# Softmax reciprocal sums spread across partitions by a DMA round trip through DRAM instead of TensorE transposes and a PSUM bank

A Trainium2 kernel in raw Bass, reviewed for correctness before it was run.

## The reference

~~~python
import numpy as np
import jax
import jax.numpy as jnp
def _softmax(x, axis=-1):
    return jax.nn.softmax(x, axis=axis)
def _gelu(x):
    return jax.nn.gelu(x, approximate=True)
def _silu(x):
    return jax.nn.silu(x)
def _sigmoid(x):
    return jax.nn.sigmoid(x)
def _layernorm(x, axis=-1, eps=1e-05):
    m = jnp.mean(x, axis=axis, keepdims=True)
    v = jnp.var(x, axis=axis, keepdims=True)
    return (x - m) / jnp.sqrt(v + eps)
def _scatter_add(tgt, idx, src, axis=0):
    return tgt.at[idx].add(src)
def _segment_sum(src, seg, n):
    return jax.ops.segment_sum(src, seg, n)
kernel_name = 'mk_adaln_d1_jaxref_r8_badde6'
def setup_inputs(seed: int=0):
    np.random.seed(seed)
    _w = jnp.asarray
    def _L0_attn_setup():
        import math
        import jax, jax.numpy as jnp
        import numpy as np
        B, S, H = (1, 256, 256)
        NH = 16
        DN = 128
        DR = 64
        DV = 128
        QL = 192
        KL = 64
        EPS = 1e-06
        ROPE_BASE = 10000.0
        def _rmsnorm(x, gamma, eps=EPS):
            return x * gamma * jax.lax.rsqrt(jnp.mean(x * x, axis=-1, keepdims=True) + eps)
        def _rope_tables(seq_len, dim, dtype):
            inv_freq = 1.0 / ROPE_BASE ** (jnp.arange(0, dim, 2, dtype=jnp.float32) / dim)
            ang = jnp.arange(seq_len, dtype=jnp.float32)[:, None] * inv_freq
            cos = jnp.concatenate([jnp.cos(ang)] * 2, axis=-1).astype(dtype)
            sin = jnp.concatenate([jnp.sin(ang)] * 2, axis=-1).astype(dtype)
            return (cos[None, :, None, :], sin[None, :, None, :])
        def _rotate_half(x):
            h = x.shape[-1] // 2
            return jnp.concatenate([-x[..., h:], x[..., :h]], axis=-1)
        key = jax.random.key(seed)
        ks = jax.random.split(key, 6)
        w = 0.02
        return {'hidden': jax.random.normal(ks[0], (B, S, H), jnp.float32), 'w_kv_a': jax.random.normal(ks[1], (H, QL + KL + DR), jnp.float32) * w, 'q_a_gamma': jnp.ones((QL,), jnp.float32), 'w_qb': jax.random.normal(ks[2], (QL, NH * (DN + DR)), jnp.float32) * w, 'kv_a_gamma': jnp.ones((KL,), jnp.float32), 'w_kvb': jax.random.normal(ks[3], (KL, NH * (DN + DV)), jnp.float32) * w, 'w_o': jax.random.normal(ks[4], (NH * DV, H), jnp.float32) * w}
    _L0_attn_in = _L0_attn_setup()
    def _L0_ffn_setup():
        import jax, jax.numpy as jnp
        import numpy as np
        B, S, H = (1, 256, 256)
        E, K, I = (16, 4, 176)
        IS = 352
        CAP = 128
        key = jax.random.key(seed)
        ks = jax.random.split(key, 8)
        sc = 0.02
        return {'hidden_states': jax.random.normal(ks[0], (B, S, H), jnp.float32), 'gate_w': jax.random.normal(ks[1], (E, H), jnp.float32) * sc, 'w_gate': jax.random.normal(ks[2], (E, H, I), jnp.float32) * sc, 'w_up': jax.random.normal(ks[3], (E, H, I), jnp.float32) * sc, 'w_down': jax.random.normal(ks[4], (E, I, H), jnp.float32) * sc, 'sw_gate': jax.random.normal(ks[5], (H, IS), jnp.float32) * sc, 'sw_up': jax.random.normal(ks[6], (H, IS), jnp.float32) * sc, 'sw_down': jax.random.normal(ks[7], (IS, H), jnp.float32) * sc}
    _L0_ffn_in = _L0_ffn_setup()
    _L0_c = _w((lambda *s: np.random.randn(*s).astype(np.float32) * 0.05)(8, 256))
    _L0_wmod = _w((lambda *s: np.random.randn(*s).astype(np.float32) * 0.05)(256, 6 * 256) * 256 ** (-0.5))
    _d = {'L0_attn_hidden': _L0_attn_in['hidden'], 'L0_attn_w_kv_a': _L0_attn_in['w_kv_a'], 'L0_attn_q_a_gamma': _L0_attn_in['q_a_gamma'], 'L0_attn_w_qb': _L0_attn_in['w_qb'], 'L0_attn_kv_a_gamma': _L0_attn_in['kv_a_gamma'], 'L0_attn_w_kvb': _L0_attn_in['w_kvb'], 'L0_attn_w_o': _L0_attn_in['w_o'], 'L0_ffn_gate_w': _L0_ffn_in['gate_w'], 'L0_ffn_w_gate': _L0_ffn_in['w_gate'], 'L0_ffn_w_up': _L0_ffn_in['w_up'], 'L0_ffn_w_down': _L0_ffn_in['w_down'], 'L0_ffn_sw_gate': _L0_ffn_in['sw_gate'], 'L0_ffn_sw_up': _L0_ffn_in['sw_up'], 'L0_ffn_sw_down': _L0_ffn_in['sw_down'], 'L0_c': _L0_c, 'L0_wmod': _L0_wmod}
    _x0 = _d['L0_attn_hidden']
    _d['L0_attn_hidden'] = jax.random.normal(jax.random.fold_in(jax.random.key(seed), 1), (8, 512, 256), dtype=_x0.dtype)
    del _x0
    return _d
def reference(L0_attn_hidden, L0_attn_w_kv_a, L0_attn_q_a_gamma, L0_attn_w_qb, L0_attn_kv_a_gamma, L0_attn_w_kvb, L0_attn_w_o, L0_ffn_gate_w, L0_ffn_w_gate, L0_ffn_w_up, L0_ffn_w_down, L0_ffn_sw_gate, L0_ffn_sw_up, L0_ffn_sw_down, L0_c, L0_wmod):
    def _L0_attn_ref(hidden, w_kv_a, q_a_gamma, w_qb, kv_a_gamma, w_kvb, w_o):
        import math
        import jax, jax.numpy as jnp
        import numpy as np
        B, S, H = (1, 256, 256)
        NH = 16
        DN = 128
        DR = 64
        DV = 128
        QL = 192
        KL = 64
        EPS = 1e-06
        ROPE_BASE = 10000.0
        def _rmsnorm(x, gamma, eps=EPS):
            return x * gamma * jax.lax.rsqrt(jnp.mean(x * x, axis=-1, keepdims=True) + eps)
        def _rope_tables(seq_len, dim, dtype):
            inv_freq = 1.0 / ROPE_BASE ** (jnp.arange(0, dim, 2, dtype=jnp.float32) / dim)
            ang = jnp.arange(seq_len, dtype=jnp.float32)[:, None] * inv_freq
            cos = jnp.concatenate([jnp.cos(ang)] * 2, axis=-1).astype(dtype)
            sin = jnp.concatenate([jnp.sin(ang)] * 2, axis=-1).astype(dtype)
            return (cos[None, :, None, :], sin[None, :, None, :])
        def _rotate_half(x):
            h = x.shape[-1] // 2
            return jnp.concatenate([-x[..., h:], x[..., :h]], axis=-1)
        b, s, _ = hidden.shape
        fused = hidden @ w_kv_a
        q_c = fused[..., :QL]
        kv_c = fused[..., QL:QL + KL]
        k_pe = fused[..., QL + KL:]
        q = _rmsnorm(q_c, q_a_gamma) @ w_qb
        q = q.reshape(b, s, NH, DN + DR)
        q_nope, q_pe = (q[..., :DN], q[..., DN:])
        kv = _rmsnorm(kv_c, kv_a_gamma) @ w_kvb
        kv = kv.reshape(b, s, NH, DN + DV)
        k_nope, v = (kv[..., :DN], kv[..., DN:])
        cos, sin = _rope_tables(s, DR, hidden.dtype)
        q_pe = q_pe * cos + _rotate_half(q_pe) * sin
        k_pe = k_pe[:, :, None, :]
        k_pe = k_pe * cos + _rotate_half(k_pe) * sin
        q_full = jnp.concatenate([q_nope, q_pe], axis=-1)
        k_full = jnp.concatenate([k_nope, jnp.broadcast_to(k_pe, (b, s, NH, DR))], axis=-1)
        scale = 1.0 / math.sqrt(DN + DR)
        scores = jnp.einsum('bqhd,bkhd->bhqk', q_full, k_full) * scale
        pos = jnp.arange(s)
        causal = pos[:, None] >= pos[None, :]
        scores = jnp.where(causal[None, None], scores, jnp.asarray(-1e+30, scores.dtype))
        probs = jax.nn.softmax(scores, axis=-1)
        attn = jnp.einsum('bhqk,bkhd->bqhd', probs, v)
        return attn.reshape(b, s, NH * DV) @ w_o
    def _L0_ffn_ref(hidden_states, gate_w, w_gate, w_up, w_down, sw_gate, sw_up, sw_down):
        import jax, jax.numpy as jnp
        import numpy as np
        B, S, H = (1, 256, 256)
        E, K, I = (16, 4, 176)
        IS = 352
        CAP = 128
        b, s, h = hidden_states.shape
        x = hidden_states.reshape(-1, h)
        T = x.shape[0]
        scores = jax.nn.softmax(x @ gate_w.T, axis=-1)
        topk_w, topk_i = jax.lax.top_k(scores, K)
        topk_w = topk_w / (topk_w.sum(-1, keepdims=True) + 1e-20)
        flat_i = topk_i.reshape(-1)
        flat_w = topk_w.reshape(-1)
        order = jnp.argsort(flat_i)
        se = flat_i[order]
        counts = jax.ops.segment_sum(jnp.ones_like(flat_i), flat_i, num_segments=E)
        starts = jnp.cumsum(counts) - counts
        rank = jnp.arange(T * K) - starts[se]
        tok = order // K
        slot = jnp.where(rank < CAP, rank, CAP)
        buf = jnp.full((E, CAP + 1), T, dtype=jnp.int32).at[se, slot].set(tok)[:, :CAP]
        wbuf = jnp.zeros((E, CAP + 1), x.dtype).at[se, slot].set(flat_w[order])[:, :CAP]
        xpad = jnp.concatenate([x, jnp.zeros((1, h), x.dtype)], axis=0)
        xg = xpad[buf]
        gact = jax.nn.silu(jnp.einsum('ech,ehi->eci', xg, w_gate))
        mid = gact * jnp.einsum('ech,ehi->eci', xg, w_up)
        eout = jnp.einsum('eci,eih->ech', mid, w_down) * wbuf[..., None]
        y = jnp.zeros((T + 1, h), x.dtype).at[buf.reshape(-1)].add(eout.reshape(-1, h))[:T]
        shared = jax.nn.silu(x @ sw_gate) * (x @ sw_up) @ sw_down
        return (y + shared).reshape(b, s, h)
    x = L0_attn_hidden
    mod = (_silu(L0_c) @ L0_wmod).reshape(L0_c.shape[0], 6, 1, -1)
    sa, ca, ga, sb, cb, gb = (mod[:, 0], mod[:, 1], mod[:, 2], mod[:, 3], mod[:, 4], mod[:, 5])
    ga = (2 * (ga >= 0) - 1) * jnp.maximum(jnp.abs(ga), 0.25)
    gb = (2 * (gb >= 0) - 1) * jnp.maximum(jnp.abs(gb), 0.25)
    h = _layernorm(x, axis=-1) * (1 + ca) + sa
    x = x + ga * _L0_attn_ref(h, L0_attn_w_kv_a, L0_attn_q_a_gamma, L0_attn_w_qb, L0_attn_kv_a_gamma, L0_attn_w_kvb, L0_attn_w_o)
    h = _layernorm(x, axis=-1) * (1 + cb) + sb
    x = x + gb * _L0_ffn_ref(h, L0_ffn_gate_w, L0_ffn_w_gate, L0_ffn_w_up, L0_ffn_w_down, L0_ffn_sw_gate, L0_ffn_sw_up, L0_ffn_sw_down)
    return x
_drawn_inputs = setup_inputs
def setup_inputs(seed=0):
    import zlib
    import numpy as np
    out = dict(_drawn_inputs(seed))
    spreads = {'L0_attn_q_a_gamma': (1.0, 0.6), 'L0_attn_kv_a_gamma': (1.0, 0.6)}
    factors = {'L0_attn_w_kv_a': 8.0,
     'L0_attn_w_qb': 8.0,
     'L0_attn_w_kvb': 8.0,
     'L0_attn_w_o': 8.0,
     'L0_ffn_gate_w': 8.0,
     'L0_ffn_w_gate': 8.0,
     'L0_ffn_w_up': 8.0,
     'L0_ffn_w_down': 8.0,
     'L0_ffn_sw_gate': 8.0,
     'L0_ffn_sw_up': 8.0,
     'L0_ffn_sw_down': 8.0,
     'L0_c': 8.0,
     'L0_wmod': 8.0}
    for name, (base, spread) in spreads.items():
        noise = np.random.default_rng([zlib.crc32(name.encode()), seed]).standard_normal(out[name].shape)
        drawn = base * np.exp(spread * noise) if base else spread * noise
        out[name] = jnp.asarray(drawn.astype(out[name].dtype))
    for name, factor in factors.items():
        out[name] = (out[name] * factor).astype(out[name].dtype)
    return out
~~~

## The kernel before

This version passed the check below.

Parts that the change does not touch are left out, as marked.

~~~python
from contextlib import ExitStack
import numpy as np
import concourse.bass as bass
from concourse import mybir
F32 = mybir.dt.float32
F32R = mybir.dt.float32r
BF16 = mybir.dt.bfloat16
I32 = mybir.dt.int32
U32 = mybir.dt.uint32
ALU = mybir.AluOpType
ACT = mybir.ActivationFunctionType
AX = mybir.AxisListType
P = 128
B, S, H = 8, 512, 256
T = B * S
NT = S // P
LAST = B - 1
NH, DN, DR, DV = 16, 128, 64, 128
QL, KL = 192, 64
QR = QL - P
FW = QL + KL + DR
NPAIR = NH // 2
NE, TOPK, IM, IS, CAP = 16, 4, 176, 352, 128
IR = IM - P
MT = [(0, 128), (128, 128), (256, 96)]
LN_EPS, RMS_EPS = 1e-5, 1e-6
SCALE = 1.0 / float(np.sqrt(DN + DR))
NEG = -1e30
FAR = 1e5
UNITS = [(h, i) for h in range(2) for i in range(NT - 1, -1, -1)]
NU = len(UNITS)
UW = [(i + 1) * P for _, i in UNITS]
UO = [sum(UW[:u]) for u in range(NU)]
SBANK = [0, 1, 2, 0, 1, 2, 0, 1]
GROUPS = [((0,), 3), ((1,), 4), ((2, 3), 2), ((4,), 0), ((5,), 1), ((6, 7), 3)]
RBANK = 4
OBANK, QBANKS = 5, [6, 7]
KV_ORDER = [2, 0, 1, 3]
SA, CA, GA, SB, CB, GB = range(6)
CHAIN_PROLOGUE, CHAIN_PAIR, CHAIN_BATCH = 37, 4, 84
COUNT_STEPS = NT + 2
class Chain:
    def __init__(self, eng, sem):
        self.eng, self.sem, self.base, self.n = eng, sem, 0, 0
    def link(self, ins):
        self.n += 1
        ins.then_inc(self.sem, 1)
    def wait(self):
        self.eng.wait_ge(self.sem, self.base + self.n)
    def step(self, ins):
        self.link(ins)
        self.wait()
def adaln_block(nc, x, wkva, wqnT, wqpe, wkT, wvT, wo, qgam, kgam, sgate, sup, sdown,
                egate, eup, edown, cT, wmod, cos, sin, out):
    xr = x.rearrange("b s h -> (b s) h")
    outr = out.rearrange("b s h -> (b s) h")
    mod_dram = nc.dram_tensor("mod_dram", (B, 4 * H), F32, kind="Internal").ap()
    gb_dram = nc.dram_tensor("gb_dram", (B, H), F32, kind="Internal").ap()
    h2_dram = nc.dram_tensor("h2_dram", (T + P, H), F32, kind="Internal").ap()
    tab_dram = nc.dram_tensor("tab_dram", (NE * CAP, 2), F32, kind="Internal").ap()
    def wait_alone(eng, semaphore, value):
        if not isinstance(value, int):
            value = eng.snap(eng.to_reg(value))
            eng.wait_ge(const_ready, 3)
        eng.wait_ge(semaphore, value)
    def rows(ap, b):
        return ap[bass.ts(b, S), :].rearrange("(t p) h -> p t h", p=P)
    with ExitStack() as ctx:
        def sb(name, shape, dt=F32):
            return ctx.enter_context(nc.sbuf_tensor(name, shape, dt))
        def sem(name):
            return ctx.enter_context(nc.semaphore(name))
        wq0h = sb("wq0h", [P, NH * P], F32R)
        wq0l = sb("wq0l", [P, NH * P], F32R)
        wq1hh = sb("wq1hh", [P, NH * P], F32R)
# ... lines 76 to 83 left out
        qg_sb = sb("qg_sb", [P, 2])
        kg_sb = sb("kg_sb", [P, KL])
        ident = sb("ident", [P, P])
        cmask = sb("cmask", [P, S])
        tri = sb("tri", [P, P])
# ... lines 89 to 116 left out
        qn = sb("qn", [P, NT, 2 * P])
        kmat = sb("kmat", [P, NT, KL + DR])
        kr1 = sb("kr1", [P, NT, DR])
        kr2 = sb("kr2", [P, NT, DR])
# ... lines 121 to 125 left out
        base = sb("base", [P, NT, H])
        qtok = sb("qtok", [P, 2 * NT, P])
        qr1 = sb("qr1", [P, 2 * NT, DR])
        qr2 = sb("qr2", [P, 2 * NT, DR])
        qTh = sb("qTh", [P, 2, S], F32R)
        qTl = sb("qTl", [P, 2, S], F32R)
        ql1t = qTh[:, 1, :]
        probs = sb("probs", [P, sum(UW)])
        pT = sb("pT", [P, 2, NT, S])
        nmax = sb("nmax", [P, NU])
        psums = sb("psums", [P, NU])
        prec = sb("prec", [P, NU])
        oT = sb("oT", [P, NPAIR, S])
        th = sb("th", [P, S])
        mid = sb("mid", [P, S])
        wide = mid
        rb = th
        midT = sb("midT", [P, 3, S])
        lgT = sb("lgT", [NE, S])
        lmax = sb("lmax", [P, NT])
        ls = sb("ls", [P, NT, NE])
        ex = sb("ex", [P, NT, NE])
        esum = sb("esum", [P, NT])
        score = sb("score", [P, NT, NE])
        top = sb("top", [P, NT, 8])
        topi = sb("topi", [P, NT, 8], U32)
        topf = sb("topf", [P, NT, TOPK])
        tsum = sb("tsum", [P, NT])
        oh = sb("oh", [P, NT, TOPK, NE])
        ohs = sb("ohs", [P, NT, TOPK, NE])
        mask = sb("mask", [P, NT, NE])
        maskb = sb("maskb", [P, NT, NE], BF16)
# ... lines 158 to 171 left out
        RX = len(xg)
        ROWS_AHEAD, GATES_AHEAD = 6, 3
# ... lines 174 to 180 left out
        mod_sb = midT[0:B].rearrange("b a s -> b (a s)").rearrange("b (a h) -> b a h", h=H)
        sgn = mid[0:B].rearrange("b (a h) -> b a h", h=H)
        pT_flat = pT[:].rearrange("p a b s -> p (a b s)")
        oT_flat = oT[:].rearrange("p a s -> p (a s)")
# ... lines 185 to 191 left out
        EW = 4 * IM + 2 * H
        ering = ([pT_flat[:, k * EW:(k + 1) * EW] for k in range(3)] + [probs[:, k * EW:(k + 1) * EW] for k in range(2)]
                 + [oT_flat[:, k * EW:(k + 1) * EW] for k in range(3)])
        RE = len(ering)
        PS = ctx.enter_context(nc.psum_tensor("PS", [P, 8, 512], F32))
# ... lines 197 to 225 left out
        kv_ps = sem("kv_ps")
        ssq_ready = sem("ssq_ready")
        k_ready = sem("k_ready")
        kq_ps = sem("kq_ps")
        kqh_ready = sem("kqh_ready")
        kql_ready = sem("kql_ready")
        q_ps = sem("q_ps")
        nope_ready = sem("nope_ready")
        rope_ready = sem("rope_ready")
        qT_ps = sem("qT_ps")
        qTh_ready = sem("qTh_ready")
        qTl_ready = sem("qTl_ready")
        s_ps = sem("s_ps")
        max_ready = sem("max_ready")
        exp_ready = sem("exp_ready")
        wide_ready = sem("wide_ready")
        r_ps = sem("r_ps")
        rb_ready = sem("rb_ready")
        pT_ps = sem("pT_ps")
        pT_act = sem("pT_act")
        pT_dve = sem("pT_dve")
        o_ps = sem("o_ps")
        oT_ready = sem("oT_ready")
        attn_ps = sem("attn_ps")
        x1_ready = sem("x1_ready")
        n2_ready = sem("n2_ready")
        h2_scaled = sem("h2_scaled")
        h2_ready = sem("h2_ready")
        h2_out = sem("h2_out")
        h2T_ps = sem("h2T_ps")
        h2T_ready = sem("h2T_ready")
        gu_ps = sem("gu_ps")
        th_ready = sem("th_ready")
# ... lines 259 to 303 left out
        def latent_ps(k):
            return PS[:, 2 + 2 * k:4 + 2 * k, :].rearrange("p a (c d) -> p (a c) d", d=KL)
        ew_g = lambda r, k: ering[r][:, k * 2 * IM:(k + 1) * 2 * IM]
        ew_d = lambda r, k, n: ering[r][0:n, 4 * IM + k * H:4 * IM + (k + 1) * H]
        @block.sync
        def _(sp):
# ... lines 310 to 322 left out
            sp.dma_start(wkva_sb[:], wkva.rearrange("(c p) n -> p c n", p=P)).then_inc(wk_in, 16)
            sp.dma_start(kg_sb[:], kgam.partition_broadcast(P)).then_inc(wk_in, 16)
            sp.dma_start(cos_sb[:], cos.rearrange("(t p) d -> p t d", p=P)).then_inc(wk_in, 16)
            sp.dma_start(sin_sb[:], sin.rearrange("(t p) d -> p t d", p=P)).then_inc(wk_in, 16)
            sp.dma_start(wv_st, wvT).then_inc(wv_in, 16)
            sp.dma_start(wo_st, wo.rearrange("(h p) n -> p h n", p=P)).then_inc(wv_in, 16)
            sp.dma_start(sg_sb[:], sgate.rearrange("(c p) n -> p c n", p=P)).then_inc(init_out, 16)
            sp.dma_start(su_sb[:], sup.rearrange("(c p) n -> p c n", p=P)).then_inc(init_out, 16)
            sp.dma_start(sd_sb[:, 0:2, :], sdown[0:2 * P].rearrange("(c p) n -> p c n", p=P)).then_inc(init_out, 16)
            sp.dma_start(sd_sb[0:MT[2][1], 2, :], sdown[2 * P:IS]).then_inc(init_out, 16)
            sp.wait_ge(mod_ready, 1)
            sp.dma_start(mod_dram, midT[0:B].rearrange("b a s -> b (a s)")[:, 2 * H:]).then_inc(mod_out, 16)
            sp.dma_start(gb_dram, mod_sb[:, GB, :]).then_inc(mod_out, 16)
            sp.wait_ge(const_ready, 3)
            sp.dma_start(h2_dram[T:T + P, :], zrow[:]).then_inc(init_out, 16)
            sp.dma_start(tab_dram.rearrange("(p e) c -> p e c", p=P), tab_init[:]).then_inc(init_out, 16)
            sp.wait_ge(mod_out, 32)
            def load_modb(b):
                sp.dma_start(modb[:].rearrange("p a h -> p (a h)"),
                             mod_dram[bass.ds(b, 1), :].rearrange("a n -> (a n)").partition_broadcast(P)
                             ).then_inc(modb_landed, 16)
            def store_batch(b):
                sp.wait_ge(h2_ready, b + 1)
                sp.dma_start(rows(h2_dram, b), h2[:]).then_inc(h2_out, 16)
                sp.wait_ge(base_ready, b + 2)
                sp.dma_start(rows(outr, b), base[:]).then_inc(base_out, 16)
            load_modb(0)
            with sp.Fori(0, B - 1) as b:
                n = b + 1
                sp.wait_ge(h1_ready, n)
                sp.wait_ge(res_ready, n)
                sp.dma_start(x_in[:], rows(xr, n)).then_inc(x_landed, 16)
                store_batch(b)
                load_modb(n)
            store_batch(B - 1)
            sp.wait_ge(scattered, B * NT * TOPK * 16)
            sp.dma_start(tab[:], tab_dram.rearrange("(p e) c -> p e c", p=P)).then_inc(tab_landed, 16)
            sp.wait_ge(added, NE * 16)
            sp.wait_ge(base_out, B * 16 + 16)
            sp.wait_ge(h2_out, B * 16 + 16)
            sp.wait_ge(init_out, 6 * 16)
        @block.gpsimd
        def _(pool):
            ch = Chain(pool, pool_chain)
            ch.link(pool.memset(ident[:], 0.0))
            ch.link(pool.memset(cmask[:], 0.0))
            ch.link(pool.memset(tri[:], 0.0))
            ch.link(pool.memset(zrow[:], 0.0))
            ch.link(pool.memset(mhalf[:], -0.5))
            ch.link(pool.memset(tab_init[:], 0.0))
            ch.wait()
            ch.link(pool.affine_select(out=ident[:], in_=ident[:], compare_op=ALU.not_equal, fill=1.0, base=0,
                                       pattern=[[-1, P]], channel_multiplier=1))
            ch.link(pool.affine_select(out=cmask[:, S - P:S], in_=cmask[:, S - P:S], compare_op=ALU.is_ge, fill=NEG, base=0,
# ... lines 377 to 487 left out
        def _(pe):
# ... lines 489 to 512 left out
            def absorb_output():
# ... lines 514 to 516 left out
                for h in range(NH):
                    p, half = h // 2, (h % 2) * KL
                    mm = pe.matmul(PS[half:half + KL, 4 + p // 2, (p % 2) * H:(p % 2 + 1) * H], wv_st[:, h, :],
                                   wo_st[:, h, :], start=True, stop=True)
                mm.then_inc(wvo_ps, 1)
            def q_project(p, g, tiles):
                cols = bass.ts(p, 2 * P)
                for t in tiles:
                    dst, tok = PS[:, QBANKS[t // 2], (t % 2) * 2 * P:(t % 2 + 1) * 2 * P], bass.ts(t, P)
                    pe.matmul(dst, ql0h[:, tok], wq0h[:, cols], start=True, stop=False)
                    pe.matmul(dst, ql0h[:, tok], wq0l[:, cols], start=False, stop=False)
# ... lines 528 to 531 left out
            def q_turn(g):
                pe.wait_ge(nope_ready, g + 1)
                pe.wait_ge(rope_ready, g + 1)
                for h in range(2):
                    for t in range(NT):
                        mm = pe.transpose(PS[:, QBANKS[h], bass.ts(t, P)], qtok[:, 2 * t + h, :], ident[:])
                    mm.then_inc(qT_ps, 1)
            def scores(g, first, units):
                for u in units:
                    h, i = UNITS[u]
                    bank, n, rows_q = SBANK[u], UW[u], bass.ts(i, P)
                    if i == NT - 1:
                        pe.wait_ge(qTl_ready, 2 * g + h + 1)
                    if u >= 3:
                        pe.wait_ge(max_ready, g * NU + u - 2)
                    elif not first:
                        pe.wait_ge(*((pT_dve, 2 * g - 1), (pT_act, 4 * g), (pT_act, 4 * g - 1))[u])
                    pe.matmul(PS[:, bank, 0:n], qTh[:, h, rows_q], kTh[:, 0:n], start=True, stop=False)
                    pe.matmul(PS[:, bank, 0:n], qTh[:, h, rows_q], kTl[:, 0:n], start=False, stop=False)
                    pe.matmul(PS[:, bank, 0:n], qTl[:, h, rows_q], kTh[:, 0:n], start=False, stop=True).then_inc(s_ps, 1)
            def turn_probs(g, first, groups):
                for k in groups:
                    units, bank = GROUPS[k]
                    pe.wait_ge(exp_ready, g * NU + units[-1] + 1)
                    if 2 <= k < 5:
                        pe.wait_ge(max_ready, g * NU + k + 4)
                    if k == 0 and not first:
                        pe.wait_ge(pT_dve, 2 * g)
                    if k == 1 and not first:
                        pe.wait_ge(rb_ready, g)
                    if k == 5:
                        pe.wait_ge(pT_act, 4 * g + 1)
                    col = 0
                    for u in units:
                        for j in range(UNITS[u][1] + 1):
                            mm = pe.transpose(PS[:, bank, col:col + P], probs[:, UO[u] + j * P:UO[u] + (j + 1) * P],
                                              ident[:])
                            col += P
                    mm.then_inc(pT_ps, 1)
            def spread_sums(g):
                pe.wait_ge(wide_ready, g + 1)
                pe.wait_ge(pT_act, 4 * g + 2)
                for t in range(NT):
                    mm = pe.transpose(PS[:, RBANK, bass.ts(t, P)], wide[:, bass.ts(NT - 1 - t, P)], ident[:])
                mm.then_inc(r_ps, 1)
            def values(g, b):
                pe.wait_ge(pT_act, (g + 1) * 4)
                pe.wait_ge(pT_dve, (g + 1) * 2)
                pe.wait_ge(oT_ready, g + 1)
                pe.wait_ge(slot_ready, b + 1)
                for j in range(NT):
                    for h in range(2):
                        mm = pe.matmul(PS[h * KL:(h + 1) * KL, OBANK, j * P:S], kmat[:, j, 0:KL],
                                       pT[:, h, j, j * P:S], start=j == 0, stop=j == NT - 1)
                mm.then_inc(o_ps, 1)
            def step(p, b, first, last, more):
                g = b * NPAIR + p
                if last:
                    pe.wait_ge(oT_ready, g)
                    pe.wait_ge(qTl_ready, 2 * g + 2)
                    output(1, 7, range(0, 3))
                else:
                    q_project(p + 1, g + 1, (0, 1))
                if first and more:
                    pe.wait_ge(mid_ready, 3 * b)
                    shared_down(0)
                scores(g, first, (3, 4))
                if last:
                    output(1, 7, range(3, NPAIR - 2))
                else:
                    q_project(p + 1, g + 1, (2, 3))
                scores(g, first, (5, 6, 7))
                if not first:
                    values(g - 1, b)
                if first and more:
                    shared_down(1)
                    pe.wait_ge(gated_ready, 2 * b - 1)
                turn_probs(g, first, (0, 1))
                if not last:
                    q_turn(g + 1)
                elif more:
                    turn_h1(b + 1, 0)
                turn_probs(g, first, (2, 3))
                if last and more:
                    turn_h1(b + 1, 1)
                turn_probs(g, first, (4, 5))
                spread_sums(g)
                if not last:
                    scores(g + 1, False, (0, 1, 2))
                if first and more:
                    pe.wait_ge(gated_ready, 2 * b)
                    ranks(b - 1)
            def ranks(b):
                pe.wait_ge(maskb_ready, b + 1)
                pe.wait_ge(before_ready, 2 * b + 1)
                pe.matmul(PS[:, OBANK, 64:64 + NT * NE], trib[:], maskb[:].rearrange("p t e -> p (t e)"),
                          start=True, stop=False)
                pe.matmul(PS[:, OBANK, 64:64 + NT * NE], onesb[:], beforeb[:].rearrange("p t e -> p (t e)"),
                          start=False, stop=True).then_inc(rank_ps, 1)
            def turn_h1(n, c):
                pe.wait_ge(h1_ready, n + 1)
                if c:
                    pe.wait_ge(hT_ready, 2 * n + 1)
                for t in range(NT):
                    mm = pe.transpose(PS[:, 6, bass.ts(t, P)], h1[:, t, bass.ts(c, P)], ident[:])
                mm.then_inc(hT_ps, 1)
            def turn_h2():
                for c in range(2):
                    for t in range(NT - 1):
                        mm = pe.transpose(PS[:, 1 + c, bass.ts(t, P)], h2[:, t, bass.ts(c, P)], ident[:])
                    mm.then_inc(h2T_ps, 1)
            def turn_h2_last():
                for c in range(2):
                    mm = pe.transpose(PS[:, 0, bass.ts(c, P)], h2[:, NT - 1, bass.ts(c, P)], ident[:])
                mm.then_inc(h2T_ps, 1)
            def ffn(b, m, banks):
                off, w = MT[m]
                wide = w + (NE if m == 2 else 0)
                for c in range(2):
                    if m == 2:
                        pe.wait_ge(h2T_ready, 4 * b + c + 3)
                    pe.matmul(PS[0:wide, banks[0], :], sg_sb[:, c, off:off + wide], h2T[:, c, :],
                              start=c == 0, stop=c == 1)
                    mm = pe.matmul(PS[0:w, banks[1], :], su_sb[:, c, off:off + w], h2T[:, c, :],
                                   start=c == 0, stop=c == 1)
                mm.then_inc(gu_ps, 1)
            def output(t, bank, pairs):
                for p in pairs:
                    mm = pe.matmul(PS[:, bank, 0:H], oT[:, p, bass.ts(t, P)], wvo[:, p, :],
                                   start=p == 0, stop=p == NPAIR - 1)
                return mm
# ... lines 663 to 673 left out
            def middle(b, n, post, pre):
                if pre:
# ... lines 676 to 679 left out
                    for k, t in enumerate(KV_ORDER):
                        if post:
                            pe.wait_ge(*((pT_act, 4 * n * NPAIR - 1), (pT_dve, 2 * n * NPAIR - 1),
                                         (pT_act, 4 * n * NPAIR), (pT_dve, 2 * n * NPAIR))[k])
                        for c in range(2):
# ... lines 685 to 687 left out
                if post:
                    values(b * NPAIR + NPAIR - 1, b)
                    pe.wait_ge(oT_ready, (b + 1) * NPAIR)
                    output(1, 7, (NPAIR - 2,))
                    output(0, 6, range(0, NPAIR - 1))
                    pe.wait_ge(oT_ready, (b + 1) * NPAIR + 1)
                    output(1, 7, (NPAIR - 1,))
                    output(0, 6, (NPAIR - 1,)).then_inc(attn_ps, 1)
# ... lines 696 to 758 left out
            def turn_rows(e):
                q = e % 2
                pe.wait_ge(xg_landed[e % RX], 16 * (e // RX + 1))
                for c in range(2):
                    mm = pe.transpose(PS[:, q, bass.ts(c, P)], xg[e % RX][:, bass.ts(c, P)], ident[:])
                mm.then_inc(xgT_ps, 1)
            def gate_up(e):
# ... lines 766 to 771 left out
            def turn_inner(e):
                q = e % 2
                pe.wait_ge(emid_ready, e + 1)
                pe.transpose(PS[:, 4 + q, 0:P], emid[:, q, 0:P], ident[:])
                pe.transpose(PS[0:IR, 4 + q, P:2 * P], emid[:, q, P:IM], ident[:]).then_inc(emT_ps, 1)
            def down(e):
                r, q = e % RE, e % 2
# ... lines 779 to 784 left out
            turn_rows(0)
            for e in range(NE):
                gate_up(e)
                if e:
                    turn_inner(e - 1)
                if e + 1 < NE:
                    turn_rows(e + 1)
                if e >= 2:
                    down(e - 2)
            turn_inner(NE - 1)
            down(NE - 2)
            down(NE - 1)
        @block.scalar
        def _(act):
            act.sem_inc(oT_ready, 1)
            act.sem_inc(h2_out, 16)
            act.sem_inc(base_out, 16)
            act.sem_inc(base_ready, 1)
            act.sem_inc(slot_ready, 1)
            act.sem_inc(entries_free, 1)
            act.wait_ge(mod_in, 64)
            act.activation(cth[:], cT_sb[:], ACT.Tanh, scale=0.5).then_inc(c_tanh, 1)
            def nope_copy(g):
                act.wait_ge(q_ps, 2 * g + 2)
                act.activation(qtok[:, :, 0:KL], qps[:, :, 0:KL], ACT.Copy).then_inc(nope_ready, 1)
            def q_high(g, h):
                act.wait_ge(qT_ps, 2 * g + h + 1)
                act.activation(qTh[:, h, :], PS[:, QBANKS[h], :], ACT.Copy).then_inc(qTh_ready, 1)
            def exps(g, units):
                for u in units:
                    act.wait_ge(max_ready, g * NU + u + 1)
                    act.activation(probs[:, UO[u]:UO[u] + UW[u]], probs[:, UO[u]:UO[u] + UW[u]], ACT.Exp, scale=-1.0,
                                   bias=nmax[:, u:u + 1], accum_out=psums[:, u:u + 1]).then_inc(exp_ready, 1)
            def group_out(g, k):
                units, bank = GROUPS[k]
                act.wait_ge(pT_ps, g * len(GROUPS) + k + 1)
                col = 0
                for u in units:
                    h, i = UNITS[u]
                    cp = act.activation(pT[:, h, 0:i + 1, bass.ts(i, P)],
                                        PS[:, bank, col:col + UW[u]].rearrange("p (j q) -> p j q", q=P), ACT.Copy)
                    col += UW[u]
                cp.then_inc(pT_act, 1)
            def sums_out(g):
                act.wait_ge(r_ps, g + 1)
                act.wait_ge(oT_ready, g + 1)
                act.activation(rb[:], PS[:, RBANK, :], ACT.Copy).then_inc(rb_ready, 1)
            def step(p, b, last, more):
                g = b * NPAIR + p
                exps(g, (3, 4))
                if not last:
                    nope_copy(g + 1)
                exps(g, (5, 6, 7))
                group_out(g, 0)
                group_out(g, 1)
                if not last:
                    q_high(g + 1, 0)
                    q_high(g + 1, 1)
                elif more:
                    turned_h1(b + 1)
                group_out(g, 2)
                group_out(g, 4)
                sums_out(g)
                if not last:
                    exps(g + 1, (0, 1, 2))
            def pairs(b, more):
                with act.Fori(1, NPAIR - 1) as p:
                    step(p, b, False, more)
                step(NPAIR - 1, b, True, more)
            def tanh_gate(b, k, m, bank):
                w = MT[m][1]
                act.wait_ge(gu_ps, 3 * b + k + 1)
                if k:
                    act.wait_ge(mid_ready, 3 * b + k)
                act.activation(th[0:w, :], PS[0:w, bank, :], ACT.Tanh, scale=0.5).then_inc(th_ready, 1)
            def turned_h1(n):
                act.wait_ge(mod1_ready, n + 1)
                for c in range(2):
                    act.wait_ge(hT_ps, 2 * n + c + 1)
                    act.activation(hT[:, c, :], PS[:, 6, :], ACT.Identity, scale=mod1[:, 2 + c:3 + c],
                                   bias=mod1[:, c:c + 1]).then_inc(hT_ready, 1)
            def turned_h2(b):
                act.wait_ge(mod2_ready, b + 1)
                for c in range(2):
                    act.wait_ge(h2T_ps, 3 * b + c + 1)
                    act.activation(h2T[:, c, 0:S - P], PS[:, 1 + c, 0:S - P], ACT.Identity, scale=mod2[:, 2 + c:3 + c],
                                   bias=mod2[:, c:c + 1]).then_inc(h2T_ready, 1)
            def turned_h2_last(b):
                act.wait_ge(h2T_ps, 3 * b + 3)
                for c in range(2):
                    act.activation(h2T[:, c, S - P:S], PS[:, 0, bass.ts(c, P)], ACT.Identity,
                                   scale=mod2[:, 2 + c:3 + c], bias=mod2[:, c:c + 1]).then_inc(h2T_ready, 1)
            def middle(b, n, post, pre):
                if pre:
                    for k, t in enumerate(KV_ORDER):
                        act.wait_ge(kv_ps, NT * n + k + 1)
                        act.activation(sq[:], PS[:, t, 0:QL], ACT.Square, scale=QL ** -0.5,
                                       accum_out=ssq[:, 0, t:t + 1]).then_inc(ssq_ready, 1)
                        act.wait_ge(ssq_ready, 2 * (NT * n + k) + 1)
                        act.activation(sq[:, 0:KL], PS[:, t, QL:QL + KL], ACT.Square, scale=KL ** -0.5,
                                       accum_out=ssq[:, 1, t:t + 1]).then_inc(ssq_ready, 1)
                        act.wait_ge(ssq_ready, 2 * (NT * n + k) + 2)
                    if not post:
                        act.wait_ge(wvo_ps, 1)
                        for a in range(4):
                            act.activation(wvo[:, 2 * a:2 * a + 2, :].rearrange("p a n -> p (a n)"), PS[:, 4 + a, :],
                                           ACT.Copy).then_inc(wvo_ready, 1)
                    for k, (dst, bank) in enumerate([(kTh, 2), (ql0h, 1)]):
                        act.wait_ge(kq_ps, 3 * n + k + 1)
                        act.activation(dst[:], PS[:, bank, :], ACT.Copy).then_inc(kqh_ready, 1)
                    act.wait_ge(kq_ps, 3 * n + 3)
                    act.activation(ql1s[0:QR, :], PS[0:QR, 0, :], ACT.Copy).then_inc(kqh_ready, 1)
                    act.activation(ql1t[QR:P, :], PS[QR:P, 0, :], ACT.Copy).then_inc(kqh_ready, 1)
                if post:
                    turned_h2(b)
# ... lines 900 to 902 left out
                if post:
                    tanh_gate(b, 0, 2, 3)
                    w = MT[2][1]
                    act.activation(lgT[:], PS[w:w + NE, 3, :], ACT.Copy).then_inc(lg_ready, 1)
                if pre:
                    q_high(n * NPAIR, 0)
# ... lines 909 to 920 left out
            for k, (high, pe_st) in enumerate([(wq0h, pe0_st), (wq1hh, pe1_st)]):
                act.wait_ge(wabs_ps, k + 1)
                for src, lo, hi in ((latent_ps(k), 0, KL), (pe_st, KL, P)):
                    act.activation(heads(high, lo, hi), src, ACT.Copy, scale=qg_sb[:, k:k + 1]).then_inc(wqh_ready, 1)
            turned_h1(0)
            middle(0, 0, False, True)
# ... lines 927 to 949 left out
            def rows_out(e):
                act.wait_ge(xgT_ps, e + 1)
                act.activation(xgT[:, e % 2, :, :].rearrange("p c s -> p (c s)"), PS[:, e % 2, 0:2 * P],
                               ACT.Copy).then_inc(xgT_ready, 1)
            def inner_out(e):
                act.wait_ge(emT_ps, e + 1)
                act.activation(emT[:, e % 2, 0, :], PS[:, 4 + e % 2, 0:P], ACT.Copy)
                act.activation(emT[0:IR, e % 2, 1, :], PS[0:IR, 4 + e % 2, P:2 * P], ACT.Copy).then_inc(emT_ready, 1)
            rows_out(0)
            for e in range(NE):
# ... lines 960 to 971 left out
        def _(dve):
# ... lines 973 to 1004 left out
            def h1_statistics(n):
                dve.wait_ge(x_landed, 16 * (n + 1))
                dve.tensor_copy(mod1[:], modT[:, 0:4, bass.ds(n, 1)].rearrange("p k b -> p (k b)")).then_inc(mod1_ready, 1)
                statistics(x_in, st, mv, var1_ready, range(NT))
            def h1_normed(n):
# ... lines 1010 to 1012 left out
            HALF = DR // 2
            def rope_parts(raw, t1, t2, heads):
                def tab(a, lo, hi):
                    return a[:, :, lo:hi].unsqueeze(2).to_broadcast([P, NT, heads, hi - lo])
                def v(a, lo, hi):
                    return a[:, :, lo:hi].rearrange("p (t h) d -> p t h d", h=heads)
# ... lines 1019 to 1021 left out
            def q_rope(g):
                parts = rope_parts(qps[:, :, KL:P], qr1, qr2, 2)
                def first():
                    dve.wait_ge(nope_ready, g + 1)
                    ch.link(parts[0]())
                def last():
                    ch.wait()
                    dve.tensor_tensor(qtok[:, :, KL:P], qr1[:], qr2[:], ALU.add).then_inc(rope_ready, 1)
                return [first, lambda: ch.link(parts[1]()), lambda: ch.link(parts[2]()), last]
            def maxima(g, units):
                for u in units:
                    wait_alone(dve, s_ps, g * NU + u + 1)
                    dve.tensor_tensor_reduce(out=probs[:, UO[u]:UO[u] + UW[u]], in0=PS[:, SBANK[u], 0:UW[u]],
                                             in1=cmask[:, S - UW[u]:S], scale=-1.0, scalar=-NEG, op0=ALU.add,
                                             op1=ALU.min, accum_out=nmax[:, u:u + 1]).then_inc(max_ready, 1)
            def invert_sums(g):
                dve.wait_ge(exp_ready, g * NU + NU)
                ch.step(dve.reciprocal(prec[:], psums[:]))
                dve.tensor_copy(wide[:].rearrange("p (t h d) -> p h t d", t=NT, h=2),
                                prec[:].rearrange("p (h t) -> p h t", h=2).unsqueeze(3).to_broadcast(
                                    [P, 2, NT, KL])).then_inc(wide_ready, 1)
            def group_out(g, k):
                units, bank = GROUPS[k]
                dve.wait_ge(pT_ps, g * len(GROUPS) + k + 1)
                col = 0
                for u in units:
                    h, i = UNITS[u]
                    cp = dve.tensor_copy(pT[:, h, 0:i + 1, bass.ts(i, P)],
                                         PS[:, bank, col:col + UW[u]].rearrange("p (j q) -> p j q", q=P))
                    col += UW[u]
                cp.then_inc(pT_dve, 1)
            def values_out(p, g):
                dve.wait_ge(o_ps, g + 1)
                dve.wait_ge(rb_ready, g + 1)
                dve.tensor_tensor(oT[:, p, :], PS[:, OBANK, :], rb[:], ALU.mult).then_inc(oT_ready, 1)
            def q_low(g, h):
                dve.wait_ge(qTh_ready, 2 * g + h + 1)
                dve.tensor_tensor(qTl[:, h, :], PS[:, QBANKS[h], :], qTh[:, h, :].bitcast(F32),
                                  ALU.subtract).then_inc(qTl_ready, 1)
            def step(p, b, first, last, more):
                g = b * NPAIR + p
                maxima(g, (3, 4))
                if first and more:
                    gated(b - 1, 0)
                if last and more:
                    h1_statistics(b + 1)
                maxima(g, (5, 6, 7))
                if not last:
                    for part in q_rope(g + 1):
                        part()
                elif more:
                    h1_normed(b + 1)
                invert_sums(g)
                if not first:
                    values_out(p - 1, g - 1)
                elif more:
                    gated(b - 1, 1)
                if not last:
                    q_low(g + 1, 0)
                group_out(g, 3)
                group_out(g, 5)
                if not last:
                    q_low(g + 1, 1)
                    maxima(g + 1, (0, 1, 2))
                if first and more:
                    slots(b - 1)
            def silu_mid(b, k, m, banks):
                w = MT[m][1]
                dve.wait_ge(th_ready, 3 * b + k + 1)
                ch.step(dve.scalar_tensor_tensor(out=mid[0:w, :], in0=th[0:w, :], scalar=1.0,
                                                 in1=PS[0:w, banks[0], :], op0=ALU.add, op1=ALU.mult))
                dve.tensor_tensor(midT[0:w, m, :], mid[0:w, :], PS[0:w, banks[1], :], ALU.mult).then_inc(mid_ready, 1)
            def over_e(a):
                return a.unsqueeze(2).to_broadcast([P, NT, NE])
            def router_scores(b):
                dve.wait_ge(lgT_ps, b + 1)
# ... lines 1098 to 1154 left out
            def middle(b, n, post, pre):
                if post:
                    values_out(NPAIR - 1, b * NPAIR + NPAIR - 1)
                if pre:
# ... lines 1159 to 1168 left out
                    ch.wait()
                    dve.tensor_tensor(kmat[:, :, KL:], kr1[:], kr2[:], ALU.add).then_inc(k_ready, 1)
                if post:
                    dve.tensor_copy(mod2[:], modT[:, 4:8, bass.ds(b, 1)].rearrange("p k b -> p (k b)")
# ... lines 1173 to 1275 left out
def kernel(**inputs):
# ... lines 1277 to 1305 left out
    for name, v in arrays.items():
        v = np.ascontiguousarray(v)
        feed[f"in_{name}"] = v
        args.append(nc.dram_tensor(f"in_{name}", v.shape, mybir.dt.from_np(v.dtype), kind="ExternalInput").ap())
    out = nc.dram_tensor("out_0", (B, S, H), F32, kind="ExternalOutput").ap()
# ... lines 1311 to 1314 left out
~~~

## The change

The attention normaliser needs each query's reciprocal row sum laid along the free axis and repeated over the 64 partitions of its head. Previously VectorE widened the reciprocals, TensorE transposed them into bank 4 and ScalarE copied them out. Now VectorE only takes the reciprocal. The sync queue then writes the small `prec` tile transposed into `inv_dram` and reads it back with a partition broadcast into a dedicated `rb` tile, which takes this work off three compute engines and out of bank 4.

~~~diff
--- before.py
+++ after.py
@@ -29,16 +29,16 @@
 FAR = 1e5
 UNITS = [(h, i) for h in range(2) for i in range(NT - 1, -1, -1)]
 NU = len(UNITS)
 UW = [(i + 1) * P for _, i in UNITS]
+UC = [h * NT + i for h, i in UNITS]
 UO = [sum(UW[:u]) for u in range(NU)]
 SBANK = [0, 1, 2, 0, 1, 2, 0, 1]
 GROUPS = [((0,), 3), ((1,), 4), ((2, 3), 2), ((4,), 0), ((5,), 1), ((6, 7), 3)]
-RBANK = 4
 OBANK, QBANKS = 5, [6, 7]
 KV_ORDER = [2, 0, 1, 3]
 SA, CA, GA, SB, CB, GB = range(6)
-CHAIN_PROLOGUE, CHAIN_PAIR, CHAIN_BATCH = 37, 4, 84
+CHAIN_PROLOGUE, CHAIN_PAIR, CHAIN_BATCH = 36, 3, 76
 COUNT_STEPS = NT + 2
 class Chain:
     def __init__(self, eng, sem):
         self.eng, self.sem, self.base, self.n = eng, sem, 0, 0
@@ -56,8 +56,9 @@
     outr = out.rearrange("b s h -> (b s) h")
     mod_dram = nc.dram_tensor("mod_dram", (B, 4 * H), F32, kind="Internal").ap()
     gb_dram = nc.dram_tensor("gb_dram", (B, H), F32, kind="Internal").ap()
     h2_dram = nc.dram_tensor("h2_dram", (T + P, H), F32, kind="Internal").ap()
+    inv_dram = nc.dram_tensor("inv_dram", (NU, P), F32, kind="Internal").ap()
     tab_dram = nc.dram_tensor("tab_dram", (NE * CAP, 2), F32, kind="Internal").ap()
     def wait_alone(eng, semaphore, value):
         if not isinstance(value, int):
             value = eng.snap(eng.to_reg(value))
@@ -137,10 +138,9 @@
         prec = sb("prec", [P, NU])
         oT = sb("oT", [P, NPAIR, S])
         th = sb("th", [P, S])
         mid = sb("mid", [P, S])
-        wide = mid
-        rb = th
+        rb = sb("rb", [P, S])
         midT = sb("midT", [P, 3, S])
         lgT = sb("lgT", [NE, S])
         lmax = sb("lmax", [P, NT])
         ls = sb("ls", [P, NT, NE])
@@ -237,11 +237,11 @@
         qTl_ready = sem("qTl_ready")
         s_ps = sem("s_ps")
         max_ready = sem("max_ready")
         exp_ready = sem("exp_ready")
-        wide_ready = sem("wide_ready")
-        r_ps = sem("r_ps")
-        rb_ready = sem("rb_ready")
+        prec_ready = sem("prec_ready")
+        inv_out = sem("inv_out")
+        rb_landed = sem("rb_landed")
         pT_ps = sem("pT_ps")
         pT_act = sem("pT_act")
         pT_dve = sem("pT_dve")
         o_ps = sem("o_ps")
@@ -340,22 +340,41 @@
             def load_modb(b):
                 sp.dma_start(modb[:].rearrange("p a h -> p (a h)"),
                              mod_dram[bass.ds(b, 1), :].rearrange("a n -> (a n)").partition_broadcast(P)
                              ).then_inc(modb_landed, 16)
-            def store_batch(b):
+            def store_h2(b):
                 sp.wait_ge(h2_ready, b + 1)
                 sp.dma_start(rows(h2_dram, b), h2[:]).then_inc(h2_out, 16)
+            def store_base(b):
                 sp.wait_ge(base_ready, b + 2)
                 sp.dma_start(rows(outr, b), base[:]).then_inc(base_out, 16)
+            def spread_sums(g):
+                sp.wait_ge(prec_ready, g + 1)
+                sp.wait_ge(rb_landed, 32 * g + 32)
+                sp.dma_start(inv_dram.rearrange("u p -> p u"), prec[:], allow_slow_non_contiguous=True).then_inc(inv_out, 16)
+                sp.wait_ge(inv_out, 16 * g + 32)
+                sp.wait_ge(oT_ready, g + 1)
+                for h in range(2):
+                    sp.dma_start(rb[h * KL:(h + 1) * KL, :],
+                                 inv_dram[h * NT:(h + 1) * NT, :].rearrange("t p -> (t p)").partition_broadcast(KL)
+                                 ).then_inc(rb_landed, 16)
             load_modb(0)
+            spread_sums(0)
             with sp.Fori(0, B - 1) as b:
                 n = b + 1
                 sp.wait_ge(h1_ready, n)
                 sp.wait_ge(res_ready, n)
                 sp.dma_start(x_in[:], rows(xr, n)).then_inc(x_landed, 16)
-                store_batch(b)
+                with sp.Fori(1, NPAIR) as p:
+                    spread_sums(b * NPAIR + p)
+                store_h2(b)
+                spread_sums(n * NPAIR)
+                store_base(b)
                 load_modb(n)
-            store_batch(B - 1)
+            with sp.Fori(1, NPAIR) as p:
+                spread_sums(LAST * NPAIR + p)
+            store_h2(LAST)
+            store_base(LAST)
             sp.wait_ge(scattered, B * NT * TOPK * 16)
             sp.dma_start(tab[:], tab_dram.rearrange("(p e) c -> p e c", p=P)).then_inc(tab_landed, 16)
             sp.wait_ge(added, NE * 16)
             sp.wait_ge(base_out, B * 16 + 16)
@@ -556,10 +575,8 @@
                     if 2 <= k < 5:
                         pe.wait_ge(max_ready, g * NU + k + 4)
                     if k == 0 and not first:
                         pe.wait_ge(pT_dve, 2 * g)
-                    if k == 1 and not first:
-                        pe.wait_ge(rb_ready, g)
                     if k == 5:
                         pe.wait_ge(pT_act, 4 * g + 1)
                     col = 0
                     for u in units:
@@ -567,14 +584,8 @@
                             mm = pe.transpose(PS[:, bank, col:col + P], probs[:, UO[u] + j * P:UO[u] + (j + 1) * P],
                                               ident[:])
                             col += P
                     mm.then_inc(pT_ps, 1)
-            def spread_sums(g):
-                pe.wait_ge(wide_ready, g + 1)
-                pe.wait_ge(pT_act, 4 * g + 2)
-                for t in range(NT):
-                    mm = pe.transpose(PS[:, RBANK, bass.ts(t, P)], wide[:, bass.ts(NT - 1 - t, P)], ident[:])
-                mm.then_inc(r_ps, 1)
             def values(g, b):
                 pe.wait_ge(pT_act, (g + 1) * 4)
                 pe.wait_ge(pT_dve, (g + 1) * 2)
                 pe.wait_ge(oT_ready, g + 1)
@@ -614,9 +625,8 @@
                 turn_probs(g, first, (2, 3))
                 if last and more:
                     turn_h1(b + 1, 1)
                 turn_probs(g, first, (4, 5))
-                spread_sums(g)
                 if not last:
                     scores(g + 1, False, (0, 1, 2))
                 if first and more:
                     pe.wait_ge(gated_ready, 2 * b)
@@ -796,8 +806,10 @@
             down(NE - 1)
         @block.scalar
         def _(act):
             act.sem_inc(oT_ready, 1)
+            act.sem_inc(inv_out, 16)
+            act.sem_inc(rb_landed, 32)
             act.sem_inc(h2_out, 16)
             act.sem_inc(base_out, 16)
             act.sem_inc(base_ready, 1)
             act.sem_inc(slot_ready, 1)
@@ -813,9 +825,9 @@
             def exps(g, units):
                 for u in units:
                     act.wait_ge(max_ready, g * NU + u + 1)
                     act.activation(probs[:, UO[u]:UO[u] + UW[u]], probs[:, UO[u]:UO[u] + UW[u]], ACT.Exp, scale=-1.0,
-                                   bias=nmax[:, u:u + 1], accum_out=psums[:, u:u + 1]).then_inc(exp_ready, 1)
+                                   bias=nmax[:, u:u + 1], accum_out=psums[:, UC[u]:UC[u] + 1]).then_inc(exp_ready, 1)
             def group_out(g, k):
                 units, bank = GROUPS[k]
                 act.wait_ge(pT_ps, g * len(GROUPS) + k + 1)
                 col = 0
@@ -824,12 +836,8 @@
                     cp = act.activation(pT[:, h, 0:i + 1, bass.ts(i, P)],
                                         PS[:, bank, col:col + UW[u]].rearrange("p (j q) -> p j q", q=P), ACT.Copy)
                     col += UW[u]
                 cp.then_inc(pT_act, 1)
-            def sums_out(g):
-                act.wait_ge(r_ps, g + 1)
-                act.wait_ge(oT_ready, g + 1)
-                act.activation(rb[:], PS[:, RBANK, :], ACT.Copy).then_inc(rb_ready, 1)
             def step(p, b, last, more):
                 g = b * NPAIR + p
                 exps(g, (3, 4))
                 if not last:
@@ -843,9 +851,8 @@
                 elif more:
                     turned_h1(b + 1)
                 group_out(g, 2)
                 group_out(g, 4)
-                sums_out(g)
                 if not last:
                     exps(g + 1, (0, 1, 2))
             def pairs(b, more):
                 with act.Fori(1, NPAIR - 1) as p:
@@ -1035,12 +1042,10 @@
                                              in1=cmask[:, S - UW[u]:S], scale=-1.0, scalar=-NEG, op0=ALU.add,
                                              op1=ALU.min, accum_out=nmax[:, u:u + 1]).then_inc(max_ready, 1)
             def invert_sums(g):
                 dve.wait_ge(exp_ready, g * NU + NU)
-                ch.step(dve.reciprocal(prec[:], psums[:]))
-                dve.tensor_copy(wide[:].rearrange("p (t h d) -> p h t d", t=NT, h=2),
-                                prec[:].rearrange("p (h t) -> p h t", h=2).unsqueeze(3).to_broadcast(
-                                    [P, 2, NT, KL])).then_inc(wide_ready, 1)
+                dve.wait_ge(inv_out, 16 * g + 16)
+                dve.reciprocal(prec[:], psums[:]).then_inc(prec_ready, 1)
             def group_out(g, k):
                 units, bank = GROUPS[k]
                 dve.wait_ge(pT_ps, g * len(GROUPS) + k + 1)
                 col = 0
@@ -1051,9 +1056,9 @@
                     col += UW[u]
                 cp.then_inc(pT_dve, 1)
             def values_out(p, g):
                 dve.wait_ge(o_ps, g + 1)
-                dve.wait_ge(rb_ready, g + 1)
+                dve.wait_ge(rb_landed, 32 * g + 64)
                 dve.tensor_tensor(oT[:, p, :], PS[:, OBANK, :], rb[:], ALU.mult).then_inc(oT_ready, 1)
             def q_low(g, h):
                 dve.wait_ge(qTh_ready, 2 * g + h + 1)
                 dve.tensor_tensor(qTl[:, h, :], PS[:, QBANKS[h], :], qTh[:, h, :].bitcast(F32),
~~~

## The check

The check is the build for the chip, then a run in the instruction-level simulator with its race detector on. The run must end, and the outputs must be finite and agree with the reference within bounds. The ways it can end:

A. it passes
B. a data race: two accesses to the same memory (SBUF, PSUM or DRAM) that nothing orders, a PSUM bank conflict among them
C. a semaphore race: a wait that different increments can meet, or an increment or clear that is not ordered with a wait and can change what the wait sees
D. deadlock or hang: instructions wait on each other for ever, whether the build finds the cycle, the simulator stops, or the run times out
E. NaN or inf turns up in an output or on the way
F. wrong values: finite, but they differ from the reference by more than the check allows
G. a read of memory that was never written or still holds another tile's data, or an access out of bounds
H. the build refuses the kernel: no space, an operand or instruction that the hardware rules do not allow, or a check of the builder such as low-precision accumulation
I. the chip stops the program with an error

## The review, before the run

**Layout.** `UC = h * NT + i` puts unit (h, i) in column h*4+i of `psums`, so `prec[:, h*4+t]` holds tile t in ascending order. The store makes `inv_dram[h*4+t, p]`. Flattening rows h*4 to h*4+3 gives index t*128+p, the query index. It lands in `rb[h*64:(h+1)*64]`, the partitions where `values` puts head h. All 128 partitions of `rb` and all 8×128 cells of `inv_dram` are written before any read. Values stay fp32 throughout.

**`psums` reuse.** The old `sums_out` held ScalarE back until the reciprocal was done. Now `exps(g+1, (0,1,2))` waits on `max_ready` from `maxima(g+1)`, which VectorE issues after `reciprocal(g)`. VectorE is FIFO, and `group_out` already lets its last copy's increment stand for earlier copies. Safe.

**`prec`.** The store waits `prec_ready >= g+1`. The next overwrite waits `inv_out >= 16*g+16`. With the 16 seeded by ScalarE, that means g stores have finished.

**`inv_dram`.** The store waits `rb_landed >= 32*g+32`, the seed of 32 plus g pairs of loads. The loads wait `inv_out >= 16*g+32`, which includes store g.

**`rb`.** The loads wait `oT_ready >= g+1`, so `values_out(g-1)` has read it. `values_out(g)` waits `32*g+64`, which needs the full 16 from both loads. The loads for g+1 need `oT_ready >= g+2`, so they cannot fill this count early.

**Bank 4.** The dropped `rb_ready` wait also guarded group 1. Its remaining reader is ScalarE's `group_out(g-1, 1)`. `scores(g, …, u=1)` already waits `pT_act >= 4*g` before `turn_probs(g)`. For the first pair, `middle` waits `pT_act 4*n*NPAIR`. The other banks keep their own waits.

**`th` and `mid`.** Both lose an alias. `silu_mid` ends its read of `th` with `ch.step`. Within a batch `tanh_gate` waits `mid_ready`, and later `max_ready` waits order the next batch's first tanh after it.

**Chain counts.** One link fewer per pair: 4→3. Eight pairs make 84→76. The prologue's single pair 0 makes 37→36. The three rope links are still waited inside `q_rope`.

**Trips on the sync queue.** Pair 0 comes first, then seven plus one in each of seven batches, then seven: 1+56+7=64. This matches 64 reciprocals and 64 `values_out` calls.

**Deadlock.**
- `spread_sums(g)` needs `invert_sums(g)` and `values_out(g-1)`. Besides pair g's exps, `invert_sums(g)` waits only for store g-1, which is issued before that pair's `oT_ready` wait.
- In VectorE's step, `invert_sums(g)` precedes `values_out(g-1)`, so there is no cycle.
- `store_h2(b)` needs `h2`, made after the last pair's values.
- `store_base(b)` needs the gating in the next batch's pair 0, which does not use that pair's `rb`.
- `load_modb(n)` still follows the `base_ready` wait.
- The `x_in` load still precedes pairs 1 to 7, so `h1_statistics` in the last pair is fed.
- The producer of `res_ready` is not shown. It must already fire before that last pair, and nothing suggests it needs `rb`.

**Build.** Semaphores are three out, three in. The transposed store has a strided last dimension, one descriptor per element according to the Trainium skill's "DMA: Bandwidth & Descriptors". That is 1024 small descriptors: slow but legal, and flagged `allow_slow_non_contiguous=True`.

**Least trusted place.** `rb = sb("rb", [P, S])` adds 2 KiB per partition to a kernel that aliases heavily. The Trainium skill's "SBUF — State Buffer" gives about 208 KiB usable. Summing visible tiles and guessing at hidden ones gives roughly 195 KiB, so it probably fits.

A second soft spot is the expert weights loaded into `probs` and `pT`. If ScalarE issues those and leaned on the old `r_ps` wait to cover group 5's transposes, that edge is gone. `pT` reuse needs a wait on the final `values` in any case, and that would cover `probs` too.

Chances: A 0.76, B 0.07, C 0.02, D 0.04, E 0.01, F 0.02, G 0.01, H 0.06, I 0.01.

Forecast: A

## The result

The version passed the check. It also gave the right result on a Trainium2 chip.

## Why

The version passed the check and gave the right result on the chip. No run with a wait left out is shown, so every slip below is not run.

**`rb` is the riskiest buffer.** In VectorE's `step`, `invert_sums(g)` stands before `values_out(p - 1, g - 1)`. So `prec_ready` can announce pair g while `rb` still holds pair g-1's numbers, not yet read. What holds the loads back is `sp.wait_ge(oT_ready, g + 1)`: a seed of 1 plus g increments, the last from `values_out` of pair g-1. Without that line the new loads could overwrite `rb` under the multiply.

**Both halves must land.** Two loads raise `rb_landed` by 16 each, over a seed of 32. After pairs 0 to g the total is 32 + 32*(g+1) = 32g+64. That is what `dve.wait_ge(rb_landed, 32 * g + 64)` asks for. The next pair's loads cannot add to it early, because they need `oT_ready >= g + 2`. A wait for 32g+48 could have passed with bytes still in flight.

**`inv_dram` and `prec`.**
- The loads follow `sp.wait_ge(inv_out, 16 * g + 32)`, so the store has landed before it is read back.
- The next store waits for both earlier loads through `rb_landed, 32 * g + 32`.
- The next reciprocal waits `inv_out, 16 * g + 16`, so the store has finished reading `prec`.
- Pair 0 meets the two reuse waits through the seeds in `act.sem_inc(inv_out, 16)` and `act.sem_inc(rb_landed, 32)`. With either seed missing, the pipeline would stop at pair 0.

**Index order.** Units run over tiles 3, 2, 1, 0 in each head. `UC` stores their sums in ascending tile order, so `"t p -> (t p)"` gives the query index. Had `psums` kept column u, block t of `rb` would have carried tile 3-t: finite, wrong values. The old code undid the reversal with `bass.ts(NT - 1 - t, P)`, which is now gone.

**Order on the sync queue.** The per-pair loop stands after the `x_in` load and before `store_h2(b)`, and pair 0 of the next batch stands before `store_base(b)`. Suppose `store_h2(b)` had stayed straight after the `x_in` load. The queue would then wait for `h2_ready` ahead of pairs 1 to 7. VectorE would wait for `inv_out` in pair 2's `invert_sums`, ahead of the work that yields `h2`. Neither could move.

**Trip counts.** One pair, then seven batches of 7 + 1, then 7, makes 64. VectorE takes 64 reciprocals and does 64 multiplies.

**Chain counts.** `invert_sums` no longer links, so a pair that is neither first nor last in its batch has three links, all from `q_rope`. That agrees with 4→3, 84→76 and 37→36.

**Bank 4.** The dropped `rb_ready` wait also kept group 1's transposes off a bank still being read. The reader left is ScalarE's `group_out` of group 1. Within a batch, `scores` at u = 1 already waits `pT_act, 4 * g` before `turn_probs(g, …)`. Between batches, the `KV_ORDER` waits include the same count.

**`psums`.** The next exps into it follow `max_ready` from maxima that VectorE issues after the reciprocal.

**What stays open.** Where `res_ready` is raised is left out, as are the loads into `ering`. The clean run shows that both were ordered well enough, but not by which line. Whether the change saves time is not shown.

## On a chip

A simulator pass leaves open real DMA timing, since the new path depends on a DRAM write being complete before two DMAs read it back, 64 times; this version also gave the right result on the chip, at a speed not shown. The Trainium skill's "DMA: Bandwidth & Descriptors" says that a shared queue does not order two DMAs and that only the full semaphore count means the data has landed, and the code waits for that count on `inv_out` and `rb_landed`.

## The review in hindsight

The forecast was right. The step that decided it was the `rb` paragraph together with the deadlock list. It noted that `32*g+64` needs the full 16 from both loads, and it saw that `invert_sums(g)` precedes `values_out(g-1)` in VectorE's order while the loads wait on `oT_ready`.

One step was weak: "It must already fire before that last pair, and nothing suggests it needs `rb`." The old order only required `res_ready` before the last pair's `h1_statistics`. In the new order `spread_sums` for pairs 1 to 7 stands behind that wait on the sync queue, so `res_ready` must fire without needing pair 1's `rb`. That is a stricter demand than the one tested. No visible line of VectorE's `step` raises `res_ready`, but parts of the helpers that it calls are left out, as is the producer, so the printed code does not settle the claim.

The SBUF sum was a guess, as the review said; the build accepted the kernel.

## What to carry to other kernels

When work moves from compute engines to a queue that issues its DMAs in order, place every wait already on that queue before or after the new steps, and check that no wait placed ahead of a new step needs what that step delivers. For each buffer of a round trip, find both waits: data landed before the read, and last reader done before the next write. When a wait is removed with its producer, list every hazard that it also covered, such as the next use of a PSUM bank, and find the remaining wait that covers it.
